# Completion tracking of the blue-plane loads in the grayscale front end of a two-buffered vision layer kernel

A Trainium2 kernel in raw Bass, reviewed for correctness before it was run.

## The reference

~~~python
import numpy as np
import jax
import jax.numpy as jnp
def _softmax(x, axis=-1):
    return jax.nn.softmax(x, axis=axis)
def _gelu(x):
    return jax.nn.gelu(x, approximate=True)
def _silu(x):
    return jax.nn.silu(x)
def _sigmoid(x):
    return jax.nn.sigmoid(x)
def _layernorm(x, axis=-1, eps=1e-05):
    m = jnp.mean(x, axis=axis, keepdims=True)
    v = jnp.var(x, axis=axis, keepdims=True)
    return (x - m) / jnp.sqrt(v + eps)
def _scatter_add(tgt, idx, src, axis=0):
    return tgt.at[idx].add(src)
def _segment_sum(src, seg, n):
    return jax.ops.segment_sum(src, seg, n)
kernel_name = 'mk_vit_tower_d1_tok_img1024_r4_ebd50e'
def setup_inputs(seed: int=0):
    np.random.seed(seed)
    _w = jnp.asarray
    def _rec_inputs():
        import jax
        import jax.numpy as jnp
        _rk = jax.random.key(seed)
        x = jax.random.uniform(jax.random.fold_in(_rk, 1), (64, 3, 256, 256), jnp.float32, 0.0, 1)
        return x
    x = _rec_inputs()
    def _L0_tok_setup():
        import jax, jax.numpy as jnp
        import numpy as np
        _GRAY_W = (0.2989, 0.587, 0.114)
        key = jax.random.key(seed)
        x = jax.random.uniform(key, (32, 3, 256, 256), dtype=jnp.float32)
        sx = jnp.array([[-3.0, 0.0, 3.0], [-10.0, 0.0, 10.0], [-3.0, 0.0, 3.0]], dtype=jnp.float32)
        scharr = jnp.stack([sx, sx.T])[:, None, :, :]
        return {'x': x, 'scharr': scharr}
    _L0_tok_all = _L0_tok_setup()
    _L0_tok_in = {k: v for k, v in _L0_tok_all.items() if k in ('scharr',)}
    del _L0_tok_all
    def _L0_attn_setup():
        import jax, jax.numpy as jnp
        import numpy as np
        import math
        D_MODEL = 256
        LAYER_ID = 6
        NUM_LAYERS = 12
        B = 8
        T = 512
        def _wkv(w, u, k, v):
            wn = -jnp.exp(w)
            def step(carry, kv):
                aa, bb, pp = carry
                kt, vt = kv
                ww = u + kt
                p = jnp.maximum(pp, ww)
                e1 = jnp.exp(pp - p)
                e2 = jnp.exp(ww - p)
                y = (e1 * aa + e2 * vt) / (e1 * bb + e2)
                ww2 = pp + wn
                p2 = jnp.maximum(ww2, kt)
                e1b = jnp.exp(ww2 - p2)
                e2b = jnp.exp(kt - p2)
                return ((e1b * aa + e2b * vt, e1b * bb + e2b, p2), y)
            Bd, Td, Cd = k.shape
            init = (jnp.zeros((Bd, Cd), k.dtype), jnp.zeros((Bd, Cd), k.dtype), jnp.full((Bd, Cd), -1e+38, k.dtype))
            kT = jnp.swapaxes(k, 0, 1)
            vT = jnp.swapaxes(v, 0, 1)
            _, ys = jax.lax.scan(step, init, (kT, vT))
            return jnp.swapaxes(ys, 0, 1)
        key = jax.random.key(seed)
        ks = jax.random.split(key, 5)
        r01 = LAYER_ID / (NUM_LAYERS - 1)
        r1a0 = 1.0 - LAYER_ID / NUM_LAYERS
        h = np.arange(D_MODEL, dtype=np.float32)
        w = (-5.0 + 8.0 * (h / (D_MODEL - 1)) ** (0.7 + 1.3 * r01)).astype(np.float32)
        zigzag = np.array([(i + 1) % 3 - 1 for i in range(D_MODEL)], np.float32) * 0.5
        u = (np.ones(D_MODEL, np.float32) * math.log(0.3) + zigzag).astype(np.float32)
        xinit = (h / D_MODEL).astype(np.float32)
        tmk = (xinit ** r1a0).reshape(1, 1, D_MODEL).astype(np.float32)
        tmv = (tmk + 0.3 * r01).astype(np.float32)
        tmr = (xinit ** (0.5 * r1a0)).reshape(1, 1, D_MODEL).astype(np.float32)
        s = 1.0 / math.sqrt(D_MODEL)
        Wk = jax.random.normal(ks[0], (D_MODEL, D_MODEL), jnp.float32) * s
        Wv = jax.random.normal(ks[1], (D_MODEL, D_MODEL), jnp.float32) * s
        Wr = jax.random.normal(ks[2], (D_MODEL, D_MODEL), jnp.float32) * s
        Wo = jax.random.normal(ks[3], (D_MODEL, D_MODEL), jnp.float32) * s
        x = jax.random.normal(ks[4], (B, T, D_MODEL), jnp.float32)
        return dict(x=x, w=jnp.asarray(w), u=jnp.asarray(u), time_mix_k=jnp.asarray(tmk), time_mix_v=jnpp if False else jnp.asarray(tmv), time_mix_r=jnp.asarray(tmr), Wk=Wk, Wv=Wv, Wr=Wr, Wo=Wo)
    _L0_attn_all = _L0_attn_setup()
    _L0_attn_in = {k: v for k, v in _L0_attn_all.items() if k in ('w', 'u', 'time_mix_k', 'time_mix_v', 'time_mix_r', 'Wk', 'Wv', 'Wr', 'Wo')}
    del _L0_attn_all
    def _L0_ffn_setup():
        import jax, jax.numpy as jnp
        import numpy as np
        B, T, D, E, H = (8, 512, 256, 8, 64)
        LN_EPS = 1e-05
        key = jax.random.key(seed)
        ks = jax.random.split(key, 4)
        return {'x': jax.random.normal(ks[0], (B, T, D), dtype=jnp.float32), 'Wg': jax.random.normal(ks[1], (E, D), dtype=jnp.float32) * 0.02, 'ln_scale': jnp.ones((E, D), dtype=jnp.float32), 'ln_bias': jnp.zeros((E, D), dtype=jnp.float32), 'W1': jax.random.normal(ks[2], (E, D, H), dtype=jnp.float32) * 0.02, 'b1': jnp.zeros((E, H), dtype=jnp.float32), 'W2': jax.random.normal(ks[3], (E, H, D), dtype=jnp.float32) * 0.02, 'b2': jnp.zeros((E, D), dtype=jnp.float32)}
    _L0_ffn_all = _L0_ffn_setup()
    _L0_ffn_in = {k: v for k, v in _L0_ffn_all.items() if k in ('Wg', 'ln_scale', 'ln_bias', 'W1', 'b1', 'W2', 'b2')}
    del _L0_ffn_all
    return {'x': x, 'L0_tok_scharr': _L0_tok_in['scharr'], 'L0_attn_w': _L0_attn_in['w'], 'L0_attn_u': _L0_attn_in['u'], 'L0_attn_time_mix_k': _L0_attn_in['time_mix_k'], 'L0_attn_time_mix_v': _L0_attn_in['time_mix_v'], 'L0_attn_time_mix_r': _L0_attn_in['time_mix_r'], 'L0_attn_Wk': _L0_attn_in['Wk'], 'L0_attn_Wv': _L0_attn_in['Wv'], 'L0_attn_Wr': _L0_attn_in['Wr'], 'L0_attn_Wo': _L0_attn_in['Wo'], 'L0_ffn_Wg': _L0_ffn_in['Wg'], 'L0_ffn_ln_scale': _L0_ffn_in['ln_scale'], 'L0_ffn_ln_bias': _L0_ffn_in['ln_bias'], 'L0_ffn_W1': _L0_ffn_in['W1'], 'L0_ffn_b1': _L0_ffn_in['b1'], 'L0_ffn_W2': _L0_ffn_in['W2'], 'L0_ffn_b2': _L0_ffn_in['b2']}
def reference(x, L0_tok_scharr, L0_attn_w, L0_attn_u, L0_attn_time_mix_k, L0_attn_time_mix_v, L0_attn_time_mix_r, L0_attn_Wk, L0_attn_Wv, L0_attn_Wr, L0_attn_Wo, L0_ffn_Wg, L0_ffn_ln_scale, L0_ffn_ln_bias, L0_ffn_W1, L0_ffn_b1, L0_ffn_W2, L0_ffn_b2):
    import jax
    import jax.numpy as jnp
    def _L0_tok_ref(x, scharr):
        import jax, jax.numpy as jnp
        import numpy as np
        _GRAY_W = (0.2989, 0.587, 0.114)
        w = jnp.asarray(_GRAY_W, dtype=x.dtype)
        gray = jnp.einsum('bchw,c->bhw', x, w)[:, None]
        edges = jax.lax.conv_general_dilated(gray, scharr, window_strides=(1, 1), padding='SAME', dimension_numbers=('NCHW', 'OIHW', 'NCHW'))
        abs_edges = jnp.sqrt(jnp.square(edges))
        edge = abs_edges.sum(axis=1) / 2
        return edge
    def _L0_attn_ref(x, w, u, time_mix_k, time_mix_v, time_mix_r, Wk, Wv, Wr, Wo):
        import jax, jax.numpy as jnp
        import numpy as np
        import math
        D_MODEL = 256
        LAYER_ID = 6
        NUM_LAYERS = 12
        B = 8
        T = 512
        def _wkv(w, u, k, v):
            wn = -jnp.exp(w)
            def step(carry, kv):
                aa, bb, pp = carry
                kt, vt = kv
                ww = u + kt
                p = jnp.maximum(pp, ww)
                e1 = jnp.exp(pp - p)
                e2 = jnp.exp(ww - p)
                y = (e1 * aa + e2 * vt) / (e1 * bb + e2)
                ww2 = pp + wn
                p2 = jnp.maximum(ww2, kt)
                e1b = jnp.exp(ww2 - p2)
                e2b = jnp.exp(kt - p2)
                return ((e1b * aa + e2b * vt, e1b * bb + e2b, p2), y)
            Bd, Td, Cd = k.shape
            init = (jnp.zeros((Bd, Cd), k.dtype), jnp.zeros((Bd, Cd), k.dtype), jnp.full((Bd, Cd), -1e+38, k.dtype))
            kT = jnp.swapaxes(k, 0, 1)
            vT = jnp.swapaxes(v, 0, 1)
            _, ys = jax.lax.scan(step, init, (kT, vT))
            return jnp.swapaxes(ys, 0, 1)
        xs = jnp.pad(x, ((0, 0), (1, 0), (0, 0)))[:, :-1]
        xk = x * time_mix_k + xs * (1.0 - time_mix_k)
        xv = x * time_mix_v + xs * (1.0 - time_mix_v)
        xr = x * time_mix_r + xs * (1.0 - time_mix_r)
        k = jnp.einsum('btc,dc->btd', xk, Wk)
        v = jnp.einsum('btc,dc->btd', xv, Wv)
        r = jnp.einsum('btc,dc->btd', xr, Wr)
        wkv = _wkv(w, u, k, v)
        rwkv = jax.nn.sigmoid(r) * wkv
        return jnp.einsum('btc,dc->btd', rwkv, Wo)
    def _L0_ffn_ref(x, Wg, ln_scale, ln_bias, W1, b1, W2, b2):
        import jax, jax.numpy as jnp
        import numpy as np
        B, T, D, E, H = (8, 512, 256, 8, 64)
        LN_EPS = 1e-05
        Bs, Ts, Ds = x.shape
        xt = x.reshape(Bs * Ts, Ds)
        logits = xt @ Wg.T
        top1 = jnp.argmax(logits, axis=-1)
        mu = jnp.mean(xt, axis=-1, keepdims=True)
        var = jnp.mean(jnp.square(xt - mu), axis=-1, keepdims=True)
        xhat = (xt - mu) * jax.lax.rsqrt(var + LN_EPS)
        n_experts = Wg.shape[0]
        def body(y, p):
            s_e, b_e, w1, bb1, w2, bb2, eid = p
            h = jax.nn.gelu((xhat * s_e + b_e) @ w1 + bb1, approximate=False)
            out = h @ w2 + bb2
            mask = (top1 == eid)[:, None].astype(out.dtype)
            return (y + mask * out, None)
        y0 = jnp.zeros_like(xt)
        y, _ = jax.lax.scan(body, y0, (ln_scale, ln_bias, W1, b1, W2, b2, jnp.arange(n_experts)))
        return y.reshape(Bs, Ts, Ds)
    h = _L0_tok_ref(x, L0_tok_scharr)
    h = h + _L0_attn_ref(_layernorm(h, axis=-1), L0_attn_w, L0_attn_u, L0_attn_time_mix_k, L0_attn_time_mix_v, L0_attn_time_mix_r, L0_attn_Wk, L0_attn_Wv, L0_attn_Wr, L0_attn_Wo)
    h = h + _L0_ffn_ref(_layernorm(h, axis=-1), L0_ffn_Wg, L0_ffn_ln_scale, L0_ffn_ln_bias, L0_ffn_W1, L0_ffn_b1, L0_ffn_W2, L0_ffn_b2)
    return h
_drawn_inputs = setup_inputs
def setup_inputs(seed=0):
    import zlib
    import numpy as np
    out = dict(_drawn_inputs(seed))
    spreads = {'L0_ffn_ln_scale': (1.0, 0.6),
     'L0_ffn_ln_bias': (0.0, 0.8),
     'L0_ffn_b1': (0.0, 0.8),
     'L0_ffn_b2': (0.0, 0.1)}
    factors = {'L0_attn_u': 4.667,
     'L0_attn_time_mix_k': 2.931,
     'L0_attn_time_mix_r': 4.915,
     'L0_ffn_W1': 5.471,
     'L0_ffn_W2': 5.185}
    for name, (base, spread) in spreads.items():
        noise = np.random.default_rng([zlib.crc32(name.encode()), seed]).standard_normal(out[name].shape)
        drawn = base * np.exp(spread * noise) if base else spread * noise
        out[name] = jnp.asarray(drawn.astype(out[name].dtype))
    for name, factor in factors.items():
        out[name] = (out[name] * factor).astype(out[name].dtype)
    return out
~~~

## The kernel before

This version failed with a semaphore race:

~~~text
SemaphoreRace: Pool (I-620) waits for semaphore $116 blue >= 32, which can be met by SP (I-77) (incremented it to 16), SP (I-78) (incremented it to 32) and also by SP (I-83) (incremented it to 48), SP (I-84) (incremented it to 64): on hardware the wait may pass after either.
~~~

Parts that the change does not touch are left out, as marked.

~~~python
import concourse.bass as bass
from concourse import mybir
from contextlib import ExitStack
F32 = mybir.dt.float32
F32R = mybir.dt.float32r
BF16 = mybir.dt.bfloat16
ALU = mybir.AluOpType
ACT = mybir.ActivationFunctionType
AXIS_X = mybir.AxisListType.X
GRAY_WEIGHTS = (0.2989, 0.587, 0.114)
LN_EPS = 1e-5
NEVER = -1e38
BONUS_CAP = 40.0
MASK_OUT = -float(2 ** 40)
LOAD, GRAY, EDGE, WKV, PROJ, FFN = range(6)
UNROLL = 4
SETUP_PARAMS, SETUP_CONV = 7, 7
SETUP_PROJECTIONS, SETUP_EXPERTS, SETUP_ALL = 11, 22, 25
CLEARED_B2, CLEARED_IDENT, CLEARED_TAPS, CLEARED_MASK = 1, 3, 7, 17
class Step:
    def __init__(self, j, u, pairs):
        self.j, self.u, self.pairs = j, u, pairs
    def first(self):
        return isinstance(self.j, int) and UNROLL * self.j + self.u == 0
    def has(self, stage):
        return not isinstance(self.j, int) or 0 <= UNROLL * self.j + self.u - stage < self.pairs
    def buf(self, stage, n=2):
        return (self.u - stage) % n
    def count(self, stage, per_pair, k, back=0):
        v = self.j * (UNROLL * per_pair) + (per_pair * (self.u - stage - back) + k)
        return min(max(0, v), per_pair * self.pairs) if isinstance(v, int) else v
    def dma_count(self, stage, dmas, n=2, back=0):
        v = self.j * (UNROLL // n * 16 * dmas) + 16 * dmas * ((self.u - stage - back) // n + 1)
        return max(0, v) if isinstance(v, int) else v
def vision_layer(nc, x, scharr, w, u, time_mix_k, time_mix_v, time_mix_r, Wk, Wv, Wr, Wo,
                 Wg, ln_scale, ln_bias, W1, b1, W2, b2, out):
    B, NCOL, T, D = x.shape
    E, _, H = W1.shape
    P = 128
    PAIRS = B // 2
    HALF = T // P
    CH = D // P
    NB = HALF * 2
    NM = E * H // P
    assert T == 256 and D == 256 and NCOL == 3 and E == 8 and E * H == 512
    assert PAIRS % UNROLL == 0 and PAIRS // UNROLL >= 2
    ROW_W, ROW_U, ROW_TM = 0, 2, (4, 6, 8)
    ROW_SCALE, ROW_BIAS, ROW_B1 = 10, 10 + E * CH, 10 + 2 * E * CH
    ROWS = ROW_B1 + NM
    ROW_TILE = 32
    TILES = T // ROW_TILE
    PITCH = D + 2
    IMAGE = (T + 2) * PITCH
    TAPS = 3 * ROW_TILE + 6
    X_DMAS = 10
    gray_dram = nc.dram_tensor("gray_dram", [2, 2, T + 2, PITCH], F32).ap()
    with ExitStack() as ctx:
        def sb(name, shape, dt=F32):
            return ctx.enter_context(nc.sbuf_tensor(name, shape, dt))
        def sem(name):
            return ctx.enter_context(nc.semaphore(name))
        planes = [sb(f"planes{i}", [P, NB, 2, D]) for i in range(2)]
        pool_turn = sb("pool_turn", [P, 1])
        rows_in = sb("rows_in", [P, TILES, 2, D])
        zero_row = sb("zero_row", [4, PITCH])
        edge = [sb(f"edge{i}", [P, NB, D]) for i in range(4)]
        normed = sb("normed", [P, NB, D])
        normed_t = sb("normed_t", [P, NB, T + 1])
        step_diff = sb("step_diff", [P, NB, T])
        mixed = [sb(f"mixed_{n}", [P, NB, T]) for n in "kvr"]
        gap = sb("gap", [P, NB, T])
        v_sb = sb("v_sb", [P, NB, T])
        gate = sb("gate", [P, NB, T])
        max_state = sb("max_state", [P, NB, T + 1])
        den_state = sb("den_state", [P, NB, T + 1])
        num_state = sb("num_state", [P, NB, T + 1])
        fresh = sb("fresh", [P, NB, T + 1])
        decay = sb("decay", [P, NB, T + 1])
        bonus = sb("bonus", [P, NB, T])
        den = sb("den", [P, NB, T])
        abs_a = sb("abs_a", [P, HALF, 2 * D])
        rwkv = sb("rwkv", [P, NB, T])
        resid = [sb(f"resid{i}", [P, NB, D]) for i in range(4)]
        normed2 = sb("normed2", [P, NB, D])
        normed2_t = sb("normed2_t", [P, CH, 2, T])
        normed2_hi, normed2_lo = [sb(f"normed2_{n}", [P, CH, 2, T], F32R) for n in ("hi", "lo")]
        route = sb("route", [P, NB, P], BF16)
        route_t = sb("route_t", [P, 2, T], BF16)
        hidden = sb("hidden", [P, NM, 2, T])
        stats = [sb(f"stats{i}", [P, NB, 6]) for i in range(2)]
        moments = [sb(f"moments{i}", [P, NB, 2]) for i in range(2)]
        log_var = [sb(f"log_var{i}", [P, NB]) for i in range(2)]
        rstd = [sb(f"rstd{i}", [P, NB]) for i in range(2)]
        neg_shift = sb("neg_shift", [P, NB])
        best = sb("best", [P, NB])
        rank = sb("rank", [P, NB, E])
        best_rank = sb("best_rank", [P, NB])
        ident = sb("ident", [P, P])
        ident_bf = sb("ident_bf", [P, P], BF16)
        taps = sb("taps", [P, 3, ROW_TILE])
        conv_w = sb("conv_w", [P, 2, ROW_TILE])
        params = sb("params", [P, ROWS])
        w_t = [sb(f"w_{n}_t", [P, CH, D]) for n in "kvro"]
        wg_t = sb("wg_t", [P, CH, ROW_TILE])
        logits_t = sb("logits_t", [P, P])
        w1_hi, w1_lo = [sb(f"w1_{n}", [P, CH, E * H], F32R) for n in ("hi", "lo")]
        b1_full = sb("b1_full", [P, NM])
        w2_sb = sb("w2_sb", [P, NM, D])
        b2_parts = sb("b2_parts", [P, D], BF16)
        mask_rows = sb("mask_rows", [P, E * H], BF16)
        exp_w = sb("exp_w", [P, CH])
        neg_exp_w = sb("neg_exp_w", [P, CH])
        cap_less_u = sb("cap_less_u", [P, CH])
        cap = sb("cap", [P, 1])
        eps = sb("eps", [P, 2])
        descending = sb("descending", [P, E])
        scharr_dj = sb("scharr_dj", [P, 6])
        w_raw = [(gate, bonus)[i // 2][:, 2 * (i % 2):2 * (i % 2) + 2, :] for i in range(4)]
        wg_raw = edge[3][0:E, 0, :]
        params_raw = edge[3][0:ROWS, 1, 0:P]
        b2_raw = edge[3][:, 2, :]
        b2_rest = edge[3][:, 3, :]
        b2_mid = den_state[:, 0, 0:128].bitcast(BF16)
        w1_scaled = resid[0][:, :, :].rearrange("p (a b) d -> p a (b d)", a=CH)
        w1_raw = hidden[:, 0:2, :, :].rearrange("p a b c -> p a (b c)")
        bank = [ctx.enter_context(nc.psum_tensor(f"bank{i}", [P, 512], F32)) for i in range(8)]
        BANK_EDGE, BANK_WO, BANK_K, BANK_V, BANK_R = (3, 5, 1, 2), (0, 1), (7, 1), (4, 1), (3, 2)
        BANK_HIDDEN, BANK_NORMED2, BANK_Y, BANK_NORMED = (4, 6, 7, 5), (4, 7), (3, 0), (7, 4)
        BANK_LOGITS_T, BANK_LOGITS, BANK_ROUTE, BANK_W = 6, 4, 5, (4, 6, 7, 0)
        logits = bank[BANK_LOGITS][:, 0:P].rearrange("p (b e) -> p b e", b=NB)[:, :, 0:E]
        route_ps = bank[BANK_ROUTE][:, 0:256].bitcast(BF16)
        params_ps, wg_ps, b1_ps = bank[0][:, 0:ROWS], bank[6][:, 0:CH * E], bank[6][:, 64:64 + NM * E]
        planes_in = [sem(f"planes_in{i}") for i in range(2)]
        s_params_in, s_scharr_dj_in, s_borders = sem("params_in"), sem("scharr_dj_in"), sem("borders")
        s_wo_in = sem("wo_in")
        s_w_in, s_wg_in, s_w1_in, s_w2_in = sem("w_in"), sem("wg_in"), sem("w1_in"), sem("w2_in")
        s_b2_in = sem("b2_in")
        s_cleared, s_built = sem("cleared"), sem("built")
        s_dve_setup, s_act_setup, s_pe_setup = sem("dve_setup"), sem("act_setup"), sem("pe_setup")
        s_blue, s_red, s_green, s_turn = sem("blue"), sem("red"), sem("green"), sem("turn")
        s_rows_loaded = sem("rows_loaded")
        stored = [sem(f"stored{i}") for i in range(4)]
        s_scaled = sem("scaled")
        s_edge_ps, s_abs, s_edge = sem("edge_ps"), sem("abs"), sem("edge_done")
        s_stats, s_moments, s_log_var, s_rstd = [[sem(f"{n}{i}") for i in range(2)] for n in (
            "stats", "moments", "log_var", "rstd")]
        s_shift, s_normed, s_normed_ps, s_normed_t = sem("shift"), sem("normed"), sem("normed_ps"), sem("normed_t")
        s_diff, s_mix_k, s_mix_v, s_mix_r = sem("diff"), sem("mix_k"), sem("mix_v"), sem("mix_r")
        s_k_ps, s_v_ps, s_r_ps, s_v, s_gate = sem("k_ps"), sem("v_ps"), sem("r_ps"), sem("v"), sem("gate")
        s_max, s_gap, s_fresh_arg, s_decay_arg, s_cap_arg, s_fresh, s_bonus = [sem(n) for n in (
            "max_done", "gap_done", "fresh_arg", "decay_arg", "cap_arg", "fresh_done", "bonus_done")]
        s_den_state, s_den, s_fresh_v, s_num_state = [sem(n) for n in (
            "den_state_done", "den_done", "fresh_v_done", "num_state_done")]
        s_log_den, s_recip, s_bonus_v, s_num, s_gated, s_rwkv = [sem(n) for n in (
            "log_den", "recip", "bonus_v", "num", "gated", "rwkv_done")]
        s_wo_ps, s_resid = sem("wo_ps"), sem("resid_done")
        s_normed2, s_normed2_ps, s_normed2_t = sem("normed2_done"), sem("normed2_ps"), sem("normed2_t_done")
        s_normed2_lo = sem("normed2_lo_done")
        s_logits_ps, s_logits_t, s_logits = sem("logits_ps"), sem("logits_t_done"), sem("logits_done")
        s_best, s_hits, s_ranked, s_best_rank, s_route, s_route_ps, s_route_t = [sem(n) for n in (
            "best_done", "hits", "ranked", "best_rank_done", "route", "route_ps", "route_t")]
        s_hidden_ps, s_masked, s_hidden, s_y_ps, s_result = [sem(n) for n in (
            "hidden_ps", "masked", "hidden_done", "y_ps", "result_done")]
        def wait(eng, semaphore, value):
            if not isinstance(value, int) or value > 0:
                eng.wait_ge(semaphore, value)
        def gray_rows(buf, half):
            return gray_dram[buf, :, 1 + half * P:1 + (half + 1) * P, 1:D + 1].rearrange("i p w -> p i w")
        def run_steps(eng, step, setup_before={}):
            for i in range(UNROLL):
                if i in setup_before:
                    setup_before[i]()
                step(Step(0, i, PAIRS))
            for i in range(UNROLL):
                if UNROLL + i in setup_before:
                    setup_before[UNROLL + i]()
                step(Step(1, i, PAIRS))
            with eng.Fori(2, PAIRS // UNROLL) as j:
                for i in range(UNROLL):
                    step(Step(j, i, PAIRS))
            for i in range(FFN):
                step(Step(PAIRS // UNROLL, i, PAIRS))
        block = ctx.enter_context(nc.Block())
        @block.sync
        def _(sp):
            def load_planes(j, c, buf):
                first = j * (UNROLL * 2) + 2 * c
                for plane in range(2):
                    for half in range(HALF):
                        src = x[bass.ds(first, 2), plane, half * P:(half + 1) * P, :]
                        sp.dma_start(planes[buf][:, 2 * half:2 * half + 2, plane, :], src.rearrange("n p w -> p n w")
                                     ).then_inc(planes_in[buf], 16)
            def load_blue(j, c, buf):
                for half in range(HALF):
                    first = j * (UNROLL * 2) + 2 * c
                    src = x[bass.ds(first, 2), 2, half * P:(half + 1) * P, :]
                    sp.dma_start(gray_rows(buf, half), src.rearrange("n p w -> p n w")).then_inc(s_blue, 16)
            load_planes(0, 0, 0)
            for dj in range(3):
                sp.dma_start(scharr_dj[ROW_TILE * dj:ROW_TILE * (dj + 1), :],
                             bass.AP(scharr.tensor, dj, [[0, ROW_TILE], [3, 6], [1, 1]]),
                             allow_slow_non_contiguous=True).then_inc(s_scharr_dj_in, 16)
            for k in range(2):
                sp.dma_start(scharr_dj[3 * ROW_TILE + 3 * k:3 * ROW_TILE + 3 * k + 3, :],
                             bass.AP(scharr.tensor, 0, [[1, 3], [3, 6], [1, 1]]),
                             allow_slow_non_contiguous=True).then_inc(s_scharr_dj_in, 16)
            rows = [(ROW_W, w.rearrange("(r c) -> r c", c=P)), (ROW_U, u.rearrange("(r c) -> r c", c=P))]
            rows += [(r, t.rearrange("a b (r c) -> (a b r) c", c=P))
                     for r, t in zip(ROW_TM, (time_mix_k, time_mix_v, time_mix_r))]
            rows += [(ROW_SCALE, ln_scale.rearrange("e (r c) -> (e r) c", c=P)),
                     (ROW_BIAS, ln_bias.rearrange("e (r c) -> (e r) c", c=P)),
                     (ROW_B1, b1.rearrange("e h -> (e h)").rearrange("(r c) -> r c", c=P))]
            sp.wait_ge(s_cleared, CLEARED_B2)
            for r, src in rows:
                sp.dma_start(params_raw[r:r + src.shape[0], :], src).then_inc(s_params_in, 16)
            for src, dst in zip((Wk, Wv, Wr), w_raw):
                sp.dma_start(dst, src.rearrange("(a p) c -> p a c", p=P)).then_inc(s_w_in, 16)
            def load_later_weights():
                for ct in range(CH):
                    sp.dma_start(w1_raw[:, ct, :].rearrange("p (e h) -> p e h", e=E),
                                 W1[:, ct * P:(ct + 1) * P, :].rearrange("e p h -> p e h")).then_inc(s_w1_in, 16)
                for i in range(3):
                    sp.dma_start(b2_raw[32 * i:32 * i + E, :], b2).then_inc(s_b2_in, 16)
                sp.dma_start(w_raw[3], Wo.rearrange("(a p) c -> p a c", p=P)).then_inc(s_wo_in, 16)
                sp.dma_start(wg_raw, Wg).then_inc(s_wg_in, 16)
                sp.dma_start(w2_sb[:, :, :], W2.rearrange("e h d -> (e h) d").rearrange("(m p) d -> p m d", p=P)
                             ).then_inc(s_w2_in, 16)
            sp.wait_ge(s_built, 1)
            for k in range(2):
                sp.dma_start(bass.AP(gray_dram.tensor, k * (T + 1) * PITCH, [[IMAGE, 4], [1, PITCH]]),
                             zero_row[:, :]).then_inc(s_borders, 16)
            sp.wait_ge(s_borders, 32)
            def step(at):
                if at.has(LOAD) and not at.first():
                    wait(sp, s_green, at.count(LOAD, 16 * HALF, 16 * HALF, back=2))
                    load_planes(at.j, at.u, at.buf(LOAD))
                if at.has(LOAD) or at.has(GRAY):
                    wait(sp, s_edge_ps, at.count(LOAD, 4, 4, back=2))
                if at.has(LOAD):
                    load_blue(at.j, at.u, at.buf(LOAD))
                if at.has(GRAY):
                    b = at.buf(GRAY)
                    wait(sp, s_green, at.count(GRAY, 16 * HALF, 16 * HALF))
                    for i in range(2):
                        base = (2 * b + i) * IMAGE
                        for dj in range(3):
                            src = bass.AP(gray_dram.tensor, base + PITCH + dj,
                                          [[PITCH, ROW_TILE], [ROW_TILE * PITCH, TILES], [1, D]])
                            sp.dma_start(rows_in[ROW_TILE * dj:ROW_TILE * (dj + 1), :, i, :], src
                                         ).then_inc(s_rows_loaded, 16)
                        for k in range(2):
                            src = bass.AP(gray_dram.tensor, base + k * (ROW_TILE + 1) * PITCH,
                                          [[1, 3], [ROW_TILE * PITCH, TILES], [1, D]])
                            first = 3 * ROW_TILE + 3 * k
                            sp.dma_start(rows_in[first:first + 3, :, i, :], src).then_inc(s_rows_loaded, 16)
                if at.has(FFN):
                    b = at.buf(FFN, 4)
                    for half in range(HALF):
                        wait(sp, s_result, at.count(FFN, 2, half + 1))
                        first = at.j * (UNROLL * 2) + 2 * (at.u - FFN)
                        dst = out[bass.ds(first, 2), half * P:(half + 1) * P, :].rearrange("n p w -> p n w")
                        sp.dma_start(dst, resid[b][:, 2 * half:2 * half + 2, :]).then_inc(stored[b], 16)
            run_steps(sp, step, {2: load_later_weights})
            for i in range(4):
                sp.wait_ge(stored[i], 16 * HALF * PAIRS // 4)
        @block.gpsimd
        def _(pool):
            pool.memset(b2_raw, 0.0).then_inc(s_cleared, 1)
            pool.memset(ident[:, :], 0.0).then_inc(s_cleared, 1)
            pool.wait_ge(s_cleared, 2)
            pool.affine_select(out=ident[:, :], in_=ident[:, :], compare_op=ALU.not_equal, fill=1.0,
                               base=0, pattern=[[-1, P]], channel_multiplier=1).then_inc(s_cleared, 1)
            pool.memset(taps[:, :, :], 0.0).then_inc(s_cleared, 1)
            pool.wait_ge(s_cleared, 4)
            for di in range(3):
                for dj in range(3):
                    rows = slice(ROW_TILE * dj, ROW_TILE * (dj + 1))
                    pool.affine_select(out=taps[rows, di, :], in_=taps[rows, di, :], compare_op=ALU.not_equal,
                                       fill=1.0, base=1 - di, pattern=[[-1, ROW_TILE]], channel_multiplier=1)
            pool.memset(taps[3 * ROW_TILE:TAPS, 2, ROW_TILE - 1:ROW_TILE], 1.0).then_inc(s_cleared, 1)
            pool.wait_ge(s_cleared, 5)
            pool.memset(taps[3 * ROW_TILE:3 * ROW_TILE + 3, 2, ROW_TILE - 1:ROW_TILE], 0.0).then_inc(s_cleared, 1)
            pool.wait_ge(s_cleared, 6)
            pool.memset(taps[3 * ROW_TILE:3 * ROW_TILE + 3, 0, 0:1], 1.0).then_inc(s_cleared, 1)
            pool.wait_ge(s_cleared, CLEARED_TAPS)
            pool.memset(mask_rows[:, :], MASK_OUT).then_inc(s_cleared, 1)
            pool.wait_ge(s_cleared, 8)
            for g in range(NM):
                rows = slice(32 * g, 32 * (g + 1))
                pool.affine_select(out=mask_rows[rows, :], in_=mask_rows[rows, :], compare_op=ALU.is_ge, fill=0.0,
                                   base=0, pattern=[[1, E * H]], channel_multiplier=-H).then_inc(s_cleared, 1)
                pool.wait_ge(s_cleared, 9 + 2 * g)
                pool.affine_select(out=mask_rows[rows, :], in_=mask_rows[rows, :], compare_op=ALU.is_ge, fill=0.0,
                                   base=H - 1, pattern=[[-1, E * H]], channel_multiplier=H).then_inc(s_cleared, 1)
                pool.wait_ge(s_cleared, 10 + 2 * g)
            pool.tensor_scalar(mask_rows[:, :], mask_rows[:, :], -1.0, MASK_OUT, ALU.mult, ALU.add
                               ).then_inc(s_cleared, 1)
            pool.memset(zero_row[:, :], 0.0)
            pool.memset(pool_turn[:, :], 0.0)
            pool.memset(normed_t[:, :, 0:1], 0.0)
            pool.memset(max_state[:, :, 0:1], NEVER)
            for t in (fresh, decay):
                pool.memset(t[:, :, 0:1], 0.0)
            for e in range(E):
                pool.memset(descending[:, e:e + 1], float(E - e))
            pool.memset(cap[:, :], BONUS_CAP)
            pool.memset(eps[:, 0:1], LN_EPS)
            pool.memset(eps[:, 1:2], LN_EPS * LN_EPS)
            pool.memset(b2_parts[:, :], 0.0)
            pool.memset(wg_t[:, :, :], 0.0)
            pool.memset(route[:, :, :], 0.0).then_inc(s_built, 1)
            def step(at):
                if not at.has(GRAY):
                    return
                b = at.buf(GRAY)
                wait(pool, s_turn, at.count(GRAY, 2, 0))
                wait(pool, s_blue, at.count(GRAY, 16 * HALF, 16 * HALF))
                wait(pool, s_scaled, at.count(GRAY, 2, 2))
                pool.tensor_tensor(pool_turn[:, :], pool_turn[:, :], pool_turn[:, :], ALU.add).then_inc(s_turn, 1)
                for half in range(HALF):
                    pool.dma_start(gray_rows(b, half), planes[b][:, 2 * half:2 * half + 2, 0, :], accum_op=ALU.add
                                   ).then_inc(s_red, 16)
                wait(pool, s_turn, at.count(GRAY, 2, 1))
                wait(pool, s_red, at.count(GRAY, 16 * HALF, 16 * HALF))
                pool.tensor_tensor(pool_turn[:, :], pool_turn[:, :], pool_turn[:, :], ALU.add).then_inc(s_turn, 1)
                for half in range(HALF):
                    pool.dma_start(gray_rows(b, half), planes[b][:, 2 * half:2 * half + 2, 1, :], accum_op=ALU.add
                                   ).then_inc(s_green, 16)
            run_steps(pool, step)
        @block.vector
        def _(dve):
            own = [0]
            def done(ins):
                own[0] += 1
                ins.then_inc(s_dve_setup, 1)
                dve.wait_ge(s_dve_setup, own[0])
            dve.wait_ge(s_scharr_dj_in, 80)
            dve.wait_ge(s_cleared, CLEARED_TAPS)
            done(dve.tensor_scalar(scharr_dj[0:TAPS, :], scharr_dj[0:TAPS, :], 0.5 * GRAY_WEIGHTS[2], None, ALU.mult))
            done(dve.tensor_copy(ident_bf[:, :], ident[:, :]))
            for di in range(3):
                for c in range(2):
                    weight = scharr_dj[0:TAPS, 3 * c + di:3 * c + di + 1]
                    if di == 0:
                        ins = dve.tensor_scalar(conv_w[0:TAPS, c, :], taps[0:TAPS, di, :], weight, None, ALU.mult)
                    else:
                        ins = dve.scalar_tensor_tensor(out=conv_w[0:TAPS, c, :], in0=taps[0:TAPS, di, :],
                                                       scalar=weight, in1=conv_w[0:TAPS, c, :],
                                                       op0=ALU.mult, op1=ALU.add)
                done(ins)
            dve.wait_ge(s_built, 1)
            done(dve.tensor_copy(best_rank[:, 0:1], cap[:, :]))
            dve.wait_ge(s_pe_setup, 1)
            done(dve.tensor_copy(params[:, :], params_ps))
            assert own[0] == SETUP_CONV
            def setup_projections():
                dve.tensor_scalar(cap_less_u[:, :], params[:, ROW_U:ROW_U + CH], -1.0, BONUS_CAP,
                                  ALU.mult, ALU.add)
                dve.wait_ge(s_act_setup, 1)
                done(dve.tensor_scalar(neg_exp_w[:, :], exp_w[:, :], -1.0, None, ALU.mult))
                dve.wait_ge(s_pe_setup, 2)
                for i in range(3):
                    scale_weights(i, 1.0)
                assert own[0] == SETUP_PROJECTIONS
            def setup_first():
                setup_projections()
                setup_experts()
            def scale_weights(i, scale):
                done(dve.tensor_scalar(w_t[i][:, :, :].rearrange("p a d -> p (a d)"), bank[BANK_W[i]][:, :],
                                       scale, None, ALU.mult))
            def setup_output_projection():
                dve.wait_ge(s_pe_setup, 3)
                scale_weights(3, 0.5)
                done(dve.tensor_copy(wg_t[:, :, 0:E], wg_ps.rearrange("p (c e) -> p c e", c=CH)))
                for m in range(NM):
                    for i in range(2):
                        rows = slice(64 * i, 64 * i + 64)
                        col = m * E + 2 * m + i
                        ins = dve.tensor_tensor(b1_full[rows, m:m + 1], b1_ps[rows, col:col + 1],
                                                params[rows, ROW_B1 + m:ROW_B1 + m + 1], ALU.add)
                done(ins)
                assert own[0] == SETUP_ALL
            def setup_experts():
                dve.wait_ge(s_w1_in, 32)
                for ct in range(CH):
                    cols = params[:, ROW_SCALE + ct:ROW_BIAS:CH]
                    done(dve.tensor_tensor(w1_scaled[:, ct, :].rearrange("p (e h) -> p e h", e=E),
                                           w1_raw[:, ct, :].rearrange("p (e h) -> p e h", e=E),
                                           cols.unsqueeze(2).to_broadcast([P, E, H]), ALU.mult))
                done(dve.tensor_copy(w1_hi[:, :, :], w1_scaled))
                done(dve.tensor_tensor(w1_lo[:, :, :], w1_scaled, w1_hi[:, :, :].bitcast(F32), ALU.subtract))
                dve.wait_ge(s_b2_in, 48)
                b2_high = b2_parts[:, :]
                done(dve.tensor_copy(b2_mid, b2_raw))
                done(dve.tensor_tensor(b2_rest, b2_raw, b2_mid, ALU.subtract))
                done(dve.tensor_copy(b2_high[0:E, :], b2_mid[0:E, :]))
                done(dve.tensor_copy(b2_mid, b2_rest))
                done(dve.tensor_copy(b2_high[32:32 + E, :], b2_mid[32:32 + E, :]))
                done(dve.tensor_tensor(b2_rest, b2_rest, b2_mid, ALU.subtract))
                done(dve.tensor_copy(b2_high[64:64 + E, :], b2_rest[64:64 + E, :]))
                assert own[0] == SETUP_EXPERTS
            def edge_sum(half, at):
                if not at.has(EDGE):
                    return
                wait(dve, s_abs, at.count(EDGE, 4, 2 * half + 2))
                hh = edge[at.buf(EDGE, 4)][:, 2 * half:2 * half + 2, :].rearrange("p i w -> p (i w)")
                dve.tensor_tensor(hh, hh, abs_a[:, half, :], ALU.add).then_inc(s_edge, 1)
            def edge_stats(at):
                if not at.has(EDGE):
                    return
                wait(dve, s_edge, at.count(EDGE, 2, 2))
                for b in range(NB):
                    ins = dve.bn_stats(stats[0][:, b, :], edge[at.buf(EDGE, 4)][:, b, :])
                ins.then_inc(s_stats[0], 1)
            def resid_stats(at):
                if not at.has(PROJ):
                    return
                wait(dve, s_resid, at.count(PROJ, 2, 2))
                for b in range(NB):
                    ins = dve.bn_stats(stats[1][:, b, :], resid[at.buf(PROJ, 4)][:, b, :])
                ins.then_inc(s_stats[1], 1)
            def aggregate(i, stage, at):
                if not at.has(stage):
                    return
                for b in range(NB):
                    ins = dve.bn_aggr(moments[i][:, b, :], stats[i][:, b, :])
                ins.then_inc(s_moments[i], 1)
            def edge_shift(at):
                if not at.has(EDGE):
                    return
                wait(dve, s_rstd[0], at.count(EDGE, 1, 1))
                dve.scalar_tensor_tensor(out=neg_shift[:, :], in0=moments[0][:, :, 0], scalar=-1.0,
                                         in1=rstd[0][:, :], op0=ALU.mult, op1=ALU.mult).then_inc(s_shift, 1)
            def step_difference(at):
                if not at.has(EDGE):
                    return
                wait(dve, s_normed_t, at.count(EDGE, 2, 2))
                dve.tensor_tensor(step_diff[:, :, :], normed_t[:, :, 1:T + 1], normed_t[:, :, 0:T],
                                  ALU.subtract).then_inc(s_diff, 1)
            def mix(i, stage, mix_done, at):
                if not at.has(stage):
                    return
                if i == 0:
                    wait(dve, s_diff, at.count(stage, 1, 1))
                for ct in range(CH):
                    seg = slice(2 * ct, 2 * ct + 2)
                    ins = dve.scalar_tensor_tensor(
                        out=mixed[i][:, seg, :], in0=step_diff[:, seg, :],
                        scalar=params[:, ROW_TM[i] + ct:ROW_TM[i] + ct + 1],
                        in1=normed_t[:, seg, 0:T], op0=ALU.mult, op1=ALU.add)
                ins.then_inc(mix_done, 1)
            def running_max(ct, at):
# ... lines 453 to 513 left out
            def residual(half, at):
                if not at.has(PROJ):
                    return
                b = at.buf(PROJ, 4)
                if half == 0:
                    wait(dve, stored[b], at.dma_count(PROJ, HALF, n=4, back=4))
                wait(dve, s_wo_ps, at.count(PROJ, 2, half + 1))
                dve.tensor_tensor(resid[b][:, 2 * half:2 * half + 2, :], pair_view(bank[BANK_WO[half]]),
                                  edge[b][:, 2 * half:2 * half + 2, :], ALU.add).then_inc(s_resid, 1)
            def normalise2(at):
# ... lines 524 to 526 left out
                for b in range(NB):
                    ins = dve.tensor_scalar(normed2[:, b, :], resid[at.buf(PROJ, 4)][:, b, :],
                                            moments[1][:, b, 0:1], rstd[1][:, b:b + 1], ALU.subtract, ALU.mult)
                ins.then_inc(s_normed2, 1)
# ... lines 531 to 566 left out
            def result(half, at):
                if not at.has(FFN):
                    return
                total = resid[at.buf(FFN, 4)][:, 2 * half:2 * half + 2, :]
                wait(dve, s_y_ps, at.count(FFN, 2, half + 1))
                dve.tensor_tensor(total, pair_view(bank[BANK_Y[half]]), total, ALU.add).then_inc(s_result, 1)
# ... lines 573 to 618 left out
        def _(act):
# ... lines 620 to 631 left out
            def absolute(n, at):
                if not at.has(EDGE):
                    return
                half, c = divmod(n, 2)
                total = edge[at.buf(EDGE, 4)][:, 2 * half:2 * half + 2, :].rearrange("p i w -> p (i w)")
                wait(act, s_edge_ps, at.count(EDGE, 4, n + 1))
                act.activation((abs_a[:, half, :], total)[c], bank[BANK_EDGE[n]][:, :], ACT.Abs).then_inc(s_abs, 1)
            def scaled(c, at):
                if not at.has(GRAY):
                    return
                b = at.buf(GRAY)
                if c == 0:
                    wait(act, planes_in[b], at.dma_count(GRAY, 2 * HALF))
                act.activation(planes[b][:, :, c, :], planes[b][:, :, c, :], ACT.Copy,
                               scale=GRAY_WEIGHTS[c] / GRAY_WEIGHTS[2]).then_inc(s_scaled, 1)
# ... lines 647 to 717 left out
            def normalise(at):
# ... lines 719 to 721 left out
                for b in range(NB):
                    ins = act.activation(normed[:, b, :], edge[at.buf(EDGE, 4)][:, b, :], ACT.Identity,
                                         bias=neg_shift[:, b:b + 1], scale=rstd[0][:, b:b + 1])
                ins.then_inc(s_normed, 1)
# ... lines 726 to 787 left out
        def _(pe):
# ... lines 789 to 875 left out
            def transpose_route(at):
# ... lines 877 to 879 left out
                for i in range(2):
                    for half in range(HALF):
                        col = i * T + half * P
                        ins = pe.transpose(route_ps[:, col:col + P], route[:, 2 * half + i, :], ident_bf[:, :])
# ... lines 884 to 897 left out
            def mask_out(at):
# ... lines 899 to 906 left out
                ins.then_inc(s_masked, 1)
            def transposed(src, ps, ct):
                for i in range(2):
                    for half in range(HALF):
                        col = i * T + half * P
                        ins = pe.transpose(ps[:, col:col + P], src[:, 2 * half + i, ct * P:(ct + 1) * P], ident[:, :])
                return ins
            def transpose_normed2(ct, at):
# ... lines 915 to 930 left out
            def route_logits(at):
# ... lines 932 to 934 left out
                for kt in range(CH):
                    for half in range(HALF):
                        for i in range(2):
                            q = 2 * half + i
# ... lines 939 to 990 left out
_INS = ['x', 'L0_tok_scharr', 'L0_attn_w', 'L0_attn_u', 'L0_attn_time_mix_k', 'L0_attn_time_mix_v',
        'L0_attn_time_mix_r', 'L0_attn_Wk', 'L0_attn_Wv', 'L0_attn_Wr', 'L0_attn_Wo', 'L0_ffn_Wg',
        'L0_ffn_ln_scale', 'L0_ffn_ln_bias', 'L0_ffn_W1', 'L0_ffn_b1', 'L0_ffn_W2', 'L0_ffn_b2']
_OUTS = [((64, 256, 256), 'float32')]
def kernel(**inputs):
# ... lines 996 to 1001 left out
    for name in _INS:
        a = _np.ascontiguousarray(inputs[name])
        arrays[f"in_{name}_dram"] = a
        args.append(nc.dram_tensor(f"in_{name}_dram", a.shape, _mybir.dt.from_np(a.dtype), kind="ExternalInput").ap())
    for i, (shape, dtype) in enumerate(_OUTS):
        dt = _mybir.dt.from_np(_np.dtype(dtype))
        args.append(nc.dram_tensor(f"out_{i}_dram", shape, dt, kind="ExternalOutput").ap())
# ... lines 1009 to 1013 left out
~~~

## The change

The grayscale image is built in DRAM: SP loads the blue plane into `gray_dram`, and Pool then adds the scaled red and green planes with accumulating DMAs. Blue loads run one pair ahead of Pool, so one counter for all of them let a wait be met by the next pair's loads. The change gives each of the two DRAM buffers its own semaphore, `blue_in[buf]`. Pool waits on the semaphore of its buffer with a per-buffer count, the scheme already used for `planes_in`.

~~~diff
--- before.py
+++ after.py
@@ -136,9 +136,10 @@
         s_w_in, s_wg_in, s_w1_in, s_w2_in = sem("w_in"), sem("wg_in"), sem("w1_in"), sem("w2_in")
         s_b2_in = sem("b2_in")
         s_cleared, s_built = sem("cleared"), sem("built")
         s_dve_setup, s_act_setup, s_pe_setup = sem("dve_setup"), sem("act_setup"), sem("pe_setup")
-        s_blue, s_red, s_green, s_turn = sem("blue"), sem("red"), sem("green"), sem("turn")
+        blue_in = [sem(f"blue_in{i}") for i in range(2)]
+        s_red, s_green, s_turn = sem("red"), sem("green"), sem("turn")
         s_rows_loaded = sem("rows_loaded")
         stored = [sem(f"stored{i}") for i in range(4)]
         s_scaled = sem("scaled")
         s_edge_ps, s_abs, s_edge = sem("edge_ps"), sem("abs"), sem("edge_done")
@@ -193,9 +194,9 @@
             def load_blue(j, c, buf):
                 for half in range(HALF):
                     first = j * (UNROLL * 2) + 2 * c
                     src = x[bass.ds(first, 2), 2, half * P:(half + 1) * P, :]
-                    sp.dma_start(gray_rows(buf, half), src.rearrange("n p w -> p n w")).then_inc(s_blue, 16)
+                    sp.dma_start(gray_rows(buf, half), src.rearrange("n p w -> p n w")).then_inc(blue_in[buf], 16)
             load_planes(0, 0, 0)
             for dj in range(3):
                 sp.dma_start(scharr_dj[ROW_TILE * dj:ROW_TILE * (dj + 1), :],
                              bass.AP(scharr.tensor, dj, [[0, ROW_TILE], [3, 6], [1, 1]]),
@@ -313,9 +314,9 @@
                 if not at.has(GRAY):
                     return
                 b = at.buf(GRAY)
                 wait(pool, s_turn, at.count(GRAY, 2, 0))
-                wait(pool, s_blue, at.count(GRAY, 16 * HALF, 16 * HALF))
+                wait(pool, blue_in[b], at.dma_count(GRAY, HALF))
                 wait(pool, s_scaled, at.count(GRAY, 2, 2))
                 pool.tensor_tensor(pool_turn[:, :], pool_turn[:, :], pool_turn[:, :], ALU.add).then_inc(s_turn, 1)
                 for half in range(HALF):
                     pool.dma_start(gray_rows(b, half), planes[b][:, 2 * half:2 * half + 2, 0, :], accum_op=ALU.add
~~~

## The check

The check is the build for the chip, then a run in the instruction-level simulator with its race detector on. The run must end, and the outputs must be finite and agree with the reference within bounds. The ways it can end:

A. it passes
B. a data race: two accesses to the same memory (SBUF, PSUM or DRAM) that nothing orders, a PSUM bank conflict among them
C. a semaphore race: a wait that different increments can meet, or an increment or clear that is not ordered with a wait and can change what the wait sees
D. deadlock or hang: instructions wait on each other for ever, whether the build finds the cycle, the simulator stops, or the run times out
E. NaN or inf turns up in an output or on the way
F. wrong values: finite, but they differ from the reference by more than the check allows
G. a read of memory that was never written or still holds another tile's data, or an access out of bounds
H. the build refuses the kernel: no space, an operand or instruction that the hardware rules do not allow, or a check of the builder such as low-precision accumulation
I. the chip stops the program with an error

## The review, before the run

**The changed semaphore.** Each pair adds 32 to `blue_in[buf]`, two DMAs of 16. Pool waits for `at.dma_count(GRAY, HALF)`, which is 64j + 32·((u−1)//2 + 1).
- u=0 is pair 4j−1, buffer 1: 64j, and 2j odd pairs have been loaded.
- u=1 is pair 4j, buffer 0: 64j+32.
- u=2 is pair 4j+1, buffer 1: 64j+32.
- u=3 is pair 4j+2, buffer 0: 64j+64.
- The epilogue, j=8 and u=0, gives 512 = 16 pairs × 32.

All of these are exact.

**Can another increment meet this wait?** The next increments of the same semaphore come from pair p+2. SP issues them after `wait(sp, s_edge_ps, at.count(LOAD, 4, 4, back=2))`, which means pair p's convolution is done. That needs pair p's rows, which SP loads only after pair p's green, which Pool issues after this very wait. The reported race is closed.

**Neighbouring DMA semaphores.**
- `s_red`: Pool waits for it before issuing anything further. Safe.
- `s_rows_loaded`: the next pair's ten DMAs follow the `s_edge_ps` wait. Safe.
- `planes_in` and `stored` are split per buffer. Safe.
- `s_green` is still a single counter. SP waits for 32(p+1) after it has already issued blue p+1. Pool can start green p+1 once blue, red and `s_scaled` allow, and it has no wait on `s_green`. ACT can supply an order, if `scaled` of pair p+1 follows `absolute` of pair p in ACT's step. That call order is not shown. If `scaled` comes first, this may be the old race on another semaphore. The Trainium skill's page "DMA: Bandwidth & Descriptors" warns of such a race: later transfers can fill the count of an earlier wait.

**Reuse of buffers.**
- `planes[buf]` is reloaded after green p−2. Safe.
- The `gray_dram` interior is overwritten after the convolution of p−2. Safe.
- Blue, red and green accumulate in order behind completed waits. Safe.
- `rows_in` is overwritten only after `s_edge_ps`. Safe.

One extra semaphore leaves the total (about 90 declared) below the 256 on the core, of which some are reserved.

**Uninitialised reads.** `gray_dram` is `[2, 2, T + 2, PITCH]` with PITCH = D+2 = 258. Its writers are:
- blue, red and green through `gray_rows`, which covers rows 1..256 and columns `1:D + 1` only;
- the two border DMAs, at offset `k * (T + 1) * PITCH` with `[[IMAGE, 4], [1, PITCH]]`, which cover rows 0 and 257 only.

Columns 0 and 257 of rows 1..256 have no writer. The SP and Pool programs are shown whole. `s_borders` counts exactly these two DMAs, and no declared semaphore fits a further border write from another queue.

The readers do touch those columns. The source `base + PITCH + dj` with runs `[1, D]` reads padded columns dj..dj+255. So dj=0 reads column 0 and dj=2 reads column 257, in every row. The halo loads with `[[1, 3], ...]` read them too, except in rows 0 and 257.

These values land in `rows_in` at the first and last image column. The taps are stacked on the contraction axis, so one NaN there makes the outputs of that column NaN whatever the weight. LayerNorm along the row then spreads it over the whole row, and the token shift and scan carry it on. No semaphore name suggests that `rows_in` is patched after its load.

If the simulator's NaN fill covers this DRAM scratch, pair 0 is already non-finite. The earlier run could stop at the semaphore race without ever reaching these reads. Only a zeroed scratch tensor would hide the gap.

**Shapes and numerics.** Scaling red and green by w/w_blue, with 0.5·w_blue in the taps, matches the reference. Nothing else changes.

The place that deserves the least trust is the pair of unwritten padding columns of `gray_dram`; second is the shared `s_green`.

Chances: A 22%, B 3%, C 18%, D 1%, E 40%, F 3%, G 11%, H 1%, I 1%.

Forecast: E.

## The result

The version produced NaN or inf.

~~~text
NonfiniteError: gray_dram has 256 nan elements, 0.390625%
~~~

## The repair

A later version passed the same check. Against the failing version:

~~~diff
--- before.py
+++ after.py
@@ -56,19 +56,18 @@
     gray_dram = nc.dram_tensor("gray_dram", [2, 2, T + 2, PITCH], F32).ap()
     with ExitStack() as ctx:
         def sb(name, shape, dt=F32):
             return ctx.enter_context(nc.sbuf_tensor(name, shape, dt))
         def sem(name):
             return ctx.enter_context(nc.semaphore(name))
         planes = [sb(f"planes{i}", [P, NB, 2, D]) for i in range(2)]
         pool_turn = sb("pool_turn", [P, 1])
         rows_in = sb("rows_in", [P, TILES, 2, D])
-        zero_row = sb("zero_row", [4, PITCH])
         edge = [sb(f"edge{i}", [P, NB, D]) for i in range(4)]
         normed = sb("normed", [P, NB, D])
         normed_t = sb("normed_t", [P, NB, T + 1])
         step_diff = sb("step_diff", [P, NB, T])
         mixed = [sb(f"mixed_{n}", [P, NB, T]) for n in "kvr"]
         gap = sb("gap", [P, NB, T])
         v_sb = sb("v_sb", [P, NB, T])
         gate = sb("gate", [P, NB, T])
         max_state = sb("max_state", [P, NB, T + 1])
@@ -116,27 +115,29 @@
         descending = sb("descending", [P, E])
         scharr_dj = sb("scharr_dj", [P, 6])
         w_raw = [(gate, bonus)[i // 2][:, 2 * (i % 2):2 * (i % 2) + 2, :] for i in range(4)]
         wg_raw = edge[3][0:E, 0, :]
         params_raw = edge[3][0:ROWS, 1, 0:P]
         b2_raw = edge[3][:, 2, :]
         b2_rest = edge[3][:, 3, :]
         b2_mid = den_state[:, 0, 0:128].bitcast(BF16)
         w1_scaled = resid[0][:, :, :].rearrange("p (a b) d -> p a (b d)", a=CH)
+        zeros = rows_in[:, :, :, :].rearrange("p t i w -> p (t i w)")[:, 0:8 * PITCH]
         w1_raw = hidden[:, 0:2, :, :].rearrange("p a b c -> p a (b c)")
         bank = [ctx.enter_context(nc.psum_tensor(f"bank{i}", [P, 512], F32)) for i in range(8)]
         BANK_EDGE, BANK_WO, BANK_K, BANK_V, BANK_R = (3, 5, 1, 2), (0, 1), (7, 1), (4, 1), (3, 2)
         BANK_HIDDEN, BANK_NORMED2, BANK_Y, BANK_NORMED = (4, 6, 7, 5), (4, 7), (3, 0), (7, 4)
         BANK_LOGITS_T, BANK_LOGITS, BANK_ROUTE, BANK_W = 6, 4, 5, (4, 6, 7, 0)
         logits = bank[BANK_LOGITS][:, 0:P].rearrange("p (b e) -> p b e", b=NB)[:, :, 0:E]
         route_ps = bank[BANK_ROUTE][:, 0:256].bitcast(BF16)
         params_ps, wg_ps, b1_ps = bank[0][:, 0:ROWS], bank[6][:, 0:CH * E], bank[6][:, 64:64 + NM * E]
         planes_in = [sem(f"planes_in{i}") for i in range(2)]
+        s_zeros = sem("zeros")
         s_params_in, s_scharr_dj_in, s_borders = sem("params_in"), sem("scharr_dj_in"), sem("borders")
         s_wo_in = sem("wo_in")
         s_w_in, s_wg_in, s_w1_in, s_w2_in = sem("w_in"), sem("wg_in"), sem("w1_in"), sem("w2_in")
         s_b2_in = sem("b2_in")
         s_cleared, s_built = sem("cleared"), sem("built")
         s_dve_setup, s_act_setup, s_pe_setup = sem("dve_setup"), sem("act_setup"), sem("pe_setup")
         blue_in = [sem(f"blue_in{i}") for i in range(2)]
         s_red, s_green, s_turn = sem("red"), sem("green"), sem("turn")
         s_rows_loaded = sem("rows_loaded")
@@ -191,18 +192,22 @@
                         src = x[bass.ds(first, 2), plane, half * P:(half + 1) * P, :]
                         sp.dma_start(planes[buf][:, 2 * half:2 * half + 2, plane, :], src.rearrange("n p w -> p n w")
                                      ).then_inc(planes_in[buf], 16)
             def load_blue(j, c, buf):
                 for half in range(HALF):
                     first = j * (UNROLL * 2) + 2 * c
                     src = x[bass.ds(first, 2), 2, half * P:(half + 1) * P, :]
                     sp.dma_start(gray_rows(buf, half), src.rearrange("n p w -> p n w")).then_inc(blue_in[buf], 16)
             load_planes(0, 0, 0)
+            sp.wait_ge(s_zeros, 1)
+            sp.dma_start(bass.AP(gray_dram.tensor, 0, [[8 * PITCH, P], [1, 8 * PITCH]]), zeros).then_inc(s_borders, 16)
+            sp.dma_start(bass.AP(gray_dram.tensor, P * 8 * PITCH, [[PITCH, 8], [1, PITCH]]), zeros[0:8, 0:PITCH]
+                         ).then_inc(s_borders, 16)
             for dj in range(3):
                 sp.dma_start(scharr_dj[ROW_TILE * dj:ROW_TILE * (dj + 1), :],
                              bass.AP(scharr.tensor, dj, [[0, ROW_TILE], [3, 6], [1, 1]]),
                              allow_slow_non_contiguous=True).then_inc(s_scharr_dj_in, 16)
             for k in range(2):
                 sp.dma_start(scharr_dj[3 * ROW_TILE + 3 * k:3 * ROW_TILE + 3 * k + 3, :],
                              bass.AP(scharr.tensor, 0, [[1, 3], [3, 6], [1, 1]]),
                              allow_slow_non_contiguous=True).then_inc(s_scharr_dj_in, 16)
             rows = [(ROW_W, w.rearrange("(r c) -> r c", c=P)), (ROW_U, u.rearrange("(r c) -> r c", c=P))]
@@ -220,29 +225,26 @@
                 for ct in range(CH):
                     sp.dma_start(w1_raw[:, ct, :].rearrange("p (e h) -> p e h", e=E),
                                  W1[:, ct * P:(ct + 1) * P, :].rearrange("e p h -> p e h")).then_inc(s_w1_in, 16)
                 for i in range(3):
                     sp.dma_start(b2_raw[32 * i:32 * i + E, :], b2).then_inc(s_b2_in, 16)
                 sp.dma_start(w_raw[3], Wo.rearrange("(a p) c -> p a c", p=P)).then_inc(s_wo_in, 16)
                 sp.dma_start(wg_raw, Wg).then_inc(s_wg_in, 16)
                 sp.dma_start(w2_sb[:, :, :], W2.rearrange("e h d -> (e h) d").rearrange("(m p) d -> p m d", p=P)
                              ).then_inc(s_w2_in, 16)
-            sp.wait_ge(s_built, 1)
-            for k in range(2):
-                sp.dma_start(bass.AP(gray_dram.tensor, k * (T + 1) * PITCH, [[IMAGE, 4], [1, PITCH]]),
-                             zero_row[:, :]).then_inc(s_borders, 16)
-            sp.wait_ge(s_borders, 32)
             def step(at):
                 if at.has(LOAD) and not at.first():
                     wait(sp, s_green, at.count(LOAD, 16 * HALF, 16 * HALF, back=2))
                     load_planes(at.j, at.u, at.buf(LOAD))
                 if at.has(LOAD) or at.has(GRAY):
                     wait(sp, s_edge_ps, at.count(LOAD, 4, 4, back=2))
+                if at.first():
+                    sp.wait_ge(s_borders, 32)
                 if at.has(LOAD):
                     load_blue(at.j, at.u, at.buf(LOAD))
                 if at.has(GRAY):
                     b = at.buf(GRAY)
                     wait(sp, s_green, at.count(GRAY, 16 * HALF, 16 * HALF))
                     for i in range(2):
                         base = (2 * b + i) * IMAGE
                         for dj in range(3):
                             src = bass.AP(gray_dram.tensor, base + PITCH + dj,
@@ -260,18 +262,19 @@
                         wait(sp, s_result, at.count(FFN, 2, half + 1))
                         first = at.j * (UNROLL * 2) + 2 * (at.u - FFN)
                         dst = out[bass.ds(first, 2), half * P:(half + 1) * P, :].rearrange("n p w -> p n w")
                         sp.dma_start(dst, resid[b][:, 2 * half:2 * half + 2, :]).then_inc(stored[b], 16)
             run_steps(sp, step, {2: load_later_weights})
             for i in range(4):
                 sp.wait_ge(stored[i], 16 * HALF * PAIRS // 4)
         @block.gpsimd
         def _(pool):
+            pool.memset(zeros, 0.0).then_inc(s_zeros, 1)
             pool.memset(b2_raw, 0.0).then_inc(s_cleared, 1)
             pool.memset(ident[:, :], 0.0).then_inc(s_cleared, 1)
             pool.wait_ge(s_cleared, 2)
             pool.affine_select(out=ident[:, :], in_=ident[:, :], compare_op=ALU.not_equal, fill=1.0,
                                base=0, pattern=[[-1, P]], channel_multiplier=1).then_inc(s_cleared, 1)
             pool.memset(taps[:, :, :], 0.0).then_inc(s_cleared, 1)
             pool.wait_ge(s_cleared, 4)
             for di in range(3):
                 for dj in range(3):
@@ -290,19 +293,18 @@
                 rows = slice(32 * g, 32 * (g + 1))
                 pool.affine_select(out=mask_rows[rows, :], in_=mask_rows[rows, :], compare_op=ALU.is_ge, fill=0.0,
                                    base=0, pattern=[[1, E * H]], channel_multiplier=-H).then_inc(s_cleared, 1)
                 pool.wait_ge(s_cleared, 9 + 2 * g)
                 pool.affine_select(out=mask_rows[rows, :], in_=mask_rows[rows, :], compare_op=ALU.is_ge, fill=0.0,
                                    base=H - 1, pattern=[[-1, E * H]], channel_multiplier=H).then_inc(s_cleared, 1)
                 pool.wait_ge(s_cleared, 10 + 2 * g)
             pool.tensor_scalar(mask_rows[:, :], mask_rows[:, :], -1.0, MASK_OUT, ALU.mult, ALU.add
                                ).then_inc(s_cleared, 1)
-            pool.memset(zero_row[:, :], 0.0)
             pool.memset(pool_turn[:, :], 0.0)
             pool.memset(normed_t[:, :, 0:1], 0.0)
             pool.memset(max_state[:, :, 0:1], NEVER)
             for t in (fresh, decay):
                 pool.memset(t[:, :, 0:1], 0.0)
             for e in range(E):
                 pool.memset(descending[:, e:e + 1], float(E - e))
             pool.memset(cap[:, :], BONUS_CAP)
             pool.memset(eps[:, 0:1], LN_EPS)
~~~

## Which parts matter

Each of these was run through the same check:

- only the part of the repair at lines 125 to 125 (from `w1_raw = hidden[:, 0:2, :, :].rearrange("p a b c -> p a (b c)")`) of the failing version: produced NaN or inf, as before
- only the part of the repair at lines 229 to 233 (from `sp.wait_ge(s_built, 1)`) of the failing version: produced NaN or inf, as before
- only the part of the repair at lines 240 to 240 (from `if at.has(LOAD):`) of the failing version: produced NaN or inf, as before
- the repair without its part at lines 65 to 65 (from `zero_row = sb("zero_row", [4, PITCH])`) of the failing version: passed the check
- the repair without its part at lines 240 to 240 (from `if at.has(LOAD):`) of the failing version: failed with a data race ("RaceCondition: Single-core race (core 0) / WRITE(gray_dram) without proper synchronization with prior op WRITE(gray_dram) that updates borders to 16, but this WRITE only waited on borders >= 0. Both are SDMA packets (numbered per (queue, engine) ring, over the whole run, in the order their producers registered them): prior is packets on HWDGE queue of SP (qSPDynamicHW) engines 0,1,2,3,4,5,6,7,8,9,10,11,12,13,14,15 (#4 on engine 0); current is packets on HWDGE queue of SP (qSPDynamicHW) engines 0,1,2,3,4,5,6,7,8,9,10,11,12,13,14,15 (#22 on engine 0): the ")

## Why

**The fault.** `gray_dram` is allocated as `[2, 2, T + 2, PITCH]`, four images of 258 × 258. Two kinds of writer fill it in the failing version:
- `gray_rows`, used by the blue load and the red and green accumulations, covers rows 1..256 and only columns `1:D + 1`.
- The two border DMAs, `bass.AP(gray_dram.tensor, k * (T + 1) * PITCH, [[IMAGE, 4], [1, PITCH]])`, cover rows 0 and 257 of each image.

Columns 0 and 257 of rows 1..256 are never written, so they keep the simulator's NaN.

**The message by arithmetic.** 256 elements at 0.390625% means an access of 65,536 elements. That is neither the whole tensor (266,256) nor a halo load (3 · 8 · 256 = 6,144). A main row load has 32 · 8 · 256 = 65,536.

That load starts at `base + PITCH + dj` with `[1, D]` runs over rows 1..256.
- dj=0 takes column 0 of all 256 rows: 256 NaN.
- dj=1 takes columns 1..256: none.
- dj=2 takes column 257: 256 NaN.

An accumulating half also covers 128 · 2 · 256 = 65,536 elements, but only interior ones, which blue has already filled. In program order the first load that fits is the dj=0 load of image 0 of the first pair. The message does not name the trip.

**The changed semaphore is not the cause.** The repair keeps `blue_in` unchanged, and that version passes. The missing columns are already there in the version before the change, whose reported failure was the semaphore race.

**The repair.** These lines cure it:
- `pool.memset(zeros, 0.0)` clears 2,064 columns of `rows_in`, borrowed before its first load. `s_zeros` orders the memset before the DMAs.
- The first zeroing DMA writes 128 · 2,064 = 264,192 elements. The second starts at `P * 8 * PITCH` = 264,192 and writes 2,064 more. Together they are 266,256, the whole tensor.

Zeros are what the reference's `padding='SAME'` asks for, so this is a cure and does not merely quiet the check.

The new wait under `at.first()` is needed as well. The zeroing now covers the interior, so the first blue load must come after it. Without that part the run ends in a data race between two writes of `gray_dram`, with "only waited on borders >= 0". On SP the same wait also puts the first `rows_in` loads after the reads of `zeros`.

**Parts that do not cure it.**
- The `zeros` view alone, the removal of the old border DMAs alone, and the new wait alone each still produced NaN or inf.
- Keeping the `zero_row` allocation passed, so deleting it is tidying.

**Not settled.** The memset, the semaphore and the two new DMAs were not run apart from the rest. A smaller repair, keeping the old border DMAs and adding zero writes of columns 0 and 257 for rows 1..256, completed before the first row load, is not run. Whether NaN would have reached `out` was not seen, because the message names `gray_dram`.

## On a chip

Yes, harm is possible: by the code, the first and last image columns would be convolved with whatever those DRAM bytes hold, and a wrong value there would pass through the row's layer norm and the scan. Zero bytes there would give the right answer; other values in general would not. This rests on the code; nothing shown says what never-written DRAM holds on a chip.

## The review in hindsight

The forecast was right. The deciding step was to list the writers of `gray_dram` by row and column and set them against the readers' address ranges: "Columns 0 and 257 of rows 1..256 have no writer", then "dj=0 reads column 0 and dj=2 reads column 257". Counting the dj=0 load as 256 NaN out of 65,536 would have given the message's figures exactly.

The review followed the NaN through the convolution, layer norm and scan. The message names the DRAM tensor itself, so that path was not needed for the failure and no run shows it.

The second suspicion, the shared `s_green`, was kept conditional on ACT code that is left out. The repaired version leaves that semaphore and its waits as they were and passes the check.

The changed lines were also read rightly: the per-buffer counts were worked out for every `u` and found exact. The review then went on past the changed lines to the buffer they feed, and that is where the fault was.

## What to carry to other kernels

For a padded scratch tensor in DRAM, list the rows and columns that each writer covers and compare them with every shifted read; top and bottom borders do not cover the left and right columns. When a change removes an early failure such as a semaphore race, review the data path behind it too, since older faults there can become the next reported failure. When initialisation is widened to the whole tensor, it starts to overlap the ordinary writers, and each of those must be ordered after it: without the wait before the first of them, the run above ended in a data race.
